# A change to a kernel

A Trainium2 kernel in raw Bass. Each change is traced through the code before it is run; then its result is given, and at the end why.

## The inputs

From the reference program:

~~~python
kernel_name = 'mk_recurrent_d1_jaxref_r4_dee1c3'
_drawn_inputs = setup_inputs
def setup_inputs(seed: int=0):
    np.random.seed(seed)
    _w = jnp.asarray
    def _L0_attn_setup():
        import jax, jax.numpy as jnp
        import numpy as np
        B, S, H = (4, 512, 512)
        key = jax.random.key(seed)
        k1, k2, k3 = jax.random.split(key, 3)
        xav_qkv = float(np.sqrt(6.0 / (H + 3 * H)))
        xav_out = float(np.sqrt(6.0 / (H + H)))
        return {'hidden_states': jax.random.normal(k1, (B, S, H), dtype=jnp.float32), 'w_qkv': jax.random.uniform(k2, (3 * H, H), minval=-xav_qkv, maxval=xav_qkv, dtype=jnp.float32), 'b_qkv': jnp.zeros((3 * H,), dtype=jnp.float32), 'w_out': jax.random.uniform(k3, (H, H), minval=-xav_out, maxval=xav_out, dtype=jnp.float32), 'b_out': jnp.zeros((H,), dtype=jnp.float32)}
    _L0_attn_in = _L0_attn_setup()
    def _L0_ffn_setup():
        import jax, jax.numpy as jnp
        import numpy as np
        TOP_K = 2
        EPS = 1e-06
        key = jax.random.key(seed)
        ks = jax.random.split(key, 5)
        B, S, D, E = (4, 512, 512, 8)
        sd = 1.0 / np.sqrt(D)
        return {'x': jax.random.normal(ks[0], (B, S, D), jnp.float32), 'router_w': jax.random.normal(ks[1], (D, E), jnp.float32) * sd, 'router_b': jnp.zeros((E,), jnp.float32), 'expert_w': jax.random.normal(ks[2], (E, D, D), jnp.float32) * sd, 'expert_b': jnp.zeros((E, D), jnp.float32), 'proj_w': jax.random.normal(ks[3], (D, D), jnp.float32) * sd, 'proj_b': jnp.zeros((D,), jnp.float32), 'norm_w': jnp.ones((D,), jnp.float32)}
    _L0_ffn_in = _L0_ffn_setup()
    _d = {'L0_attn_hidden_states': _L0_attn_in['hidden_states'], 'L0_attn_w_qkv': _L0_attn_in['w_qkv'], 'L0_attn_b_qkv': _L0_attn_in['b_qkv'], 'L0_attn_w_out': _L0_attn_in['w_out'], 'L0_attn_b_out': _L0_attn_in['b_out'], 'L0_ffn_router_w': _L0_ffn_in['router_w'], 'L0_ffn_router_b': _L0_ffn_in['router_b'], 'L0_ffn_expert_w': _L0_ffn_in['expert_w'], 'L0_ffn_expert_b': _L0_ffn_in['expert_b'], 'L0_ffn_proj_w': _L0_ffn_in['proj_w'], 'L0_ffn_proj_b': _L0_ffn_in['proj_b'], 'L0_ffn_norm_w': _L0_ffn_in['norm_w']}
    _x0 = _d['L0_attn_hidden_states']
    _d['L0_attn_hidden_states'] = jax.random.normal(jax.random.fold_in(jax.random.key(seed), 1), (2, 1024, 512), dtype=_x0.dtype)
    del _x0
    return _d
def setup_inputs(seed=0):
    import zlib
    import numpy as np
    out = dict(_drawn_inputs(seed))
    spreads = {'L0_attn_b_qkv': (0.0, 0.1),
     'L0_attn_b_out': (0.0, 0.1),
     'L0_ffn_router_b': (0.0, 0.446),
     'L0_ffn_expert_b': (0.0, 0.8),
     'L0_ffn_proj_b': (0.0, 0.387),
     'L0_ffn_norm_w': (1.0, 0.2)}
    factors = {}
    for name, (base, spread) in spreads.items():
        noise = np.random.default_rng([zlib.crc32(name.encode()), seed]).standard_normal(out[name].shape)
        drawn = base * np.exp(spread * noise) if base else spread * noise
        out[name] = jnp.asarray(drawn.astype(out[name].dtype))
    for name, factor in factors.items():
        out[name] = (out[name] * factor).astype(out[name].dtype)
    return out
~~~

## The kernel

This version passes the check below. Parts that the changes do not touch are left out, as marked.

~~~python
from contextlib import ExitStack
import concourse.bass as bass
from concourse import mybir
P = 128
F32 = mybir.dt.float32
F32R = mybir.dt.float32r
I32 = mybir.dt.int32
ALU = mybir.AluOpType
ACT = mybir.ActivationFunctionType
AX = mybir.AxisListType
ds = bass.ds
LN_EPS = 1e-5
# ... lines 13 to 16 left out
        self.eng, self.sem, self.base, self.k, self.total = eng, sem, 0, 0, 0
# ... lines 18 to 27 left out
def gated_attention_moe(nc, x, w_qkv, b_qkv, w_out_t, b_out, router_w, router_b,
                        expert_w, expert_b, proj_w, proj_b, norm_w, out):
    B, S, D = x.shape
    E = router_w.shape[1]
    T = B * S
    KC = D // P
    G = T // P
    GB = S // P
    QB = 4
    NB = GB // QB
    NP = E + 2
    SLOT_TILES = 2 * T // P + E - 1
    LAST = SLOT_TILES - 1
    EARLY = (2, 0, E - 1, 1)
    LATER = (3, 4, 5, 6, E)
    BY_BUFFER = EARLY + (5, 6)
    SCALE = float(D) ** -0.5
    assert D == KC * P == 512 and GB == NB * QB == 2 * KC and B == 2
    x_v = x.rearrange("b (t p) h -> b p t h", p=P)
    x_g = x.rearrange("b (t p) h -> (b t) p h", p=P)
    out_g = out.rearrange("b (t p) h -> (b t) p h", p=P)
    wqkv_v = w_qkv.rearrange("(w c p) h -> w p c h", w=3, p=P)
    wout_v = w_out_t.rearrange("(c p) n -> p c n", p=P)
    expert_v = expert_w.rearrange("e (p c) f -> e p c f", p=P)
    proj_v = proj_w.rearrange("(c p) f -> p c f", p=P)
    rows_d = nc.dram_tensor("rows_scratch", (SLOT_TILES * P + T, D), F32).ap()
    s_d = nc.dram_tensor("s_scratch", (S, D), F32).ap()
    y_d = nc.dram_tensor("y_scratch", (SLOT_TILES * P, D), F32).ap()
    nw_d = nc.dram_tensor("nw_scratch", (2 * KC, P, D), F32).ap()
    mw_d = nc.dram_tensor("mw_scratch", (2 * KC, P, D), F32).ap()
    rows_g = rows_d.rearrange("(i p) h -> i p h", p=P)
# ... lines 59 to 64 stand in the diff
    U = {}
    for k in ([("v", 0, t) for t in range(GB)]
              + [u for i in range(NB) for u in [("t", 0, i, n) for n in range(KC)]
                 + [("a", 0, QB * i + j) for j in range(QB)]]
              + [("e", i) for i in range(SLOT_TILES)]
              + [("v", 1, t) for t in range(GB)]
              + [("t", 1, 0, n) for n in range(KC)]
              + [("p", p, s) for p in range(2) for s in range(2)]
              + [u for j in range(GB) for u in ([("p", j + 2, 0), ("p", j + 2, 1)] if j + 2 < GB else [])
                 + ([("t", 1, 1, n) for n in range(KC)] if j == QB - 2 else []) + [("a", 1, j)]]):
        U[k] = len(U)
    TU = {}
    for k in ([("c", 0), ("c", 1), ("c", 2)]
              + [u for j in range(GB) for u in [("t", j)] + ([("c", j + 3)] if j + 3 < GB else [])]):
        TU[k] = len(TU)
    with ExitStack() as ctx:
        def sb(name, shape, dt=F32, stack=ctx):
            return stack.enter_context(nc.sbuf_tensor(name, shape, dt))
        def sem(name):
            return ctx.enter_context(nc.semaphore(name))
        def sems(name, n):
            return [sem(f"{name}{i}") for i in range(n)]
        def bank(k):
            return ab[:, U[k] % 2, :]
# ... lines 89 to 95 left out
        yt_own = sb("yt_own", [P, 2, D])
# ... lines 97 to 105 left out
        rw = sb("rw", [P, KC, NP])
        rw_hl = sb("rw_hl", [P, KC, 2, NP], F32R)
        rb_bc = sb("rb_bc", [P, NP])
        sbias = sb("sbias", [P, D])
        w1 = sb("w1", [P, G])
        w2 = sb("w2", [P, G])
        pos1 = sb("pos1", [P, G], I32)
        pos2 = sb("pos2", [P, G], I32)
        texp = sb("texp", [P, SLOT_TILES], I32)
        idv = sb("idv", [P, 1], I32)
        with ExitStack() as a:
            xs = sb("xs", [P, 4, D], F32, a)
        st_h = sb("st_h", [P, 2, KC, P], F32R)
        st_l = sb("st_l", [P, 2, KC, P], F32R)
        with ExitStack() as a:
            nw1 = sb("nw1", [P, 2, KC, D], F32R, a)
        xb = sb("xb", [P, GB, D])
        wraw = xb[:, :, :].rearrange("p (a c) n -> p a c n", a=2)
# ... lines 124 to 130 stand in the diff
            xt_h = sb("xt_h", [P, KC, S], F32R, a)
            xt_l = sb("xt_l", [P, KC, S], F32R, a)
            v_h = sb("v_h", [P, GB, D], F32R, a)
            v_l = sb("v_l", [P, GB, D], F32R, a)
            mw = sb("mw", [P, 2, KC, D], F32R, a)
            t_h = sb("t_h", [P, KC, QB * P], F32R, a)
            t_l = sb("t_l", [P, KC, QB * P], F32R, a)
            pt_h = sb("pt_h", [P, 2, GB, P], F32R, a)
            pt_l = sb("pt_l", [P, 2, GB, P], F32R, a)
            prob = sb("prob", [P, S], F32, a)
            so = sb("so", [P, 2, D], F32, a)
        nw_h, nw_l = nw[:, 0, :, :], nw[:, 1, :, :]
        mw_h, mw_l = mw[:, 0, :, :], mw[:, 1, :, :]
        with ExitStack() as a:
            raw = [sb(f"raw_{n}", [P, KC, D], F32, a) for n in ("q", "k", "v", "o")]
        with ExitStack() as a:
            bt_h = sb("bt_h", [P, KC, QB * P], F32R, a)
            bt_l = sb("bt_l", [P, KC, QB * P], F32R, a)
            xb1 = sb("xb1", [P, GB, D], F32, a)
        xbs = (xb, xb1)
        sent_rows = xb1
        zeros = xn[:, 0:1, :]
        with ExitStack() as a:
            W = sb("W", [P, E, 2, KC, D], F32R, a)
            bias_e = sb("bias_e", [P, E, D], F32, a)
            pw_h = sb("pw_h", [P, KC, D], F32R, a)
# ... lines 157 to 162 stand in the diff
            sb("expert_3_high", [P, KC, D], F32R, a)
            raw_3 = sb("raw_3", [P, KC, D], F32, a)
            sb("expert_4_high", [P, KC, D], F32R, a)
            raw_4 = sb("raw_4", [P, KC, D], F32, a)
            sb("experts_5_to_7", [P, 3, 2, KC, D], F32R, a)
            sb("biases_kept", [P, E, D], F32, a)
            sb("pw_high", [P, KC, D], F32R, a)
            raw_p = sb("raw_p", [P, KC, D], F32, a)
        with ExitStack() as a:
            xt1_h = sb("xt1_h", [P, KC, S], F32R, a)
            xt1_l = sb("xt1_l", [P, KC, S], F32R, a)
            v1_h = sb("v1_h", [P, GB, D], F32R, a)
            v1_l = sb("v1_l", [P, GB, D], F32R, a)
            mw1 = sb("mw1", [P, 2, KC, D], F32R, a)
            t1_h = sb("t1_h", [P, KC, QB * P], F32R, a)
            t1_l = sb("t1_l", [P, KC, QB * P], F32R, a)
            p1_h = sb("p1_h", [P, GB, P], F32R, a)
            p1_l = sb("p1_l", [P, GB, P], F32R, a)
            prob1 = sb("prob1", [P, S], F32, a)
# ... lines 182 to 191 left out
        with ExitStack() as a:
            sb("keys_kept", [P, 2, KC, S], F32R, a)
# ... lines 194 to 196 left out
        rows = (xn[:, 0, :], xn[:, 1, :], xg[:, 0, :], xg[:, 1, :])
        pairs = (xn, xg)
# ... lines 199 to 212 left out
        sc = ctx.enter_context(nc.psum_tensor("sc", [P, 2, 2, 512], F32))
        tp = ctx.enter_context(nc.psum_tensor("tp", [P, 2, KC, P], F32))
        ab = ctx.enter_context(nc.psum_tensor("ab", [P, 2, D], F32))
        vo_in = sems("vo_in", KC)
        qk_in = sems("qk_in", 2)
        vec_in = sem("vec_in")
        rw_in = sem("rw_in")
        x_in = sems("x_in", KC)
        x1_in = sems("x1_in", 2)
# ... lines 222 to 238 left out
        xn_st = sems("xn_st", 4)
# ... lines 240 to 246 left out
        ab_full = sem("ab_full")
        ab_hi = sem("ab_hi")
        ab_read = sem("ab_read")
        s_done = sem("s_done")
        mx = sem("mx")
        exp_done = sem("exp_done")
        ptr_done = sem("ptr_done")
        pt_hi = sem("pt_hi")
        pt_lo = sem("pt_lo")
        so_st = sems("so_st", 2)
        a_done = sem("a_done")
        cnt = sem("cnt")
        cnt_read = sem("cnt_read")
        gate_d = sem("gate_d")
        gate_e = sem("gate_e")
        routed = sem("routed")
        pl = sem("pl")
        zero_set = sem("zero_set")
        zero_in = sem("zero_in")
# ... lines 266 to 272 stand in the diff
        w_lp = sem("w_lp")
        be_in = sems("be_in", E)
        pair_in = sems("pair_in", 2)
        g_t = sem("g_t")
        g_hi = sem("g_hi")
        g_lo = sem("g_lo")
        silu_d = sem("silu_d")
        y_st = sems("y_st", 4)
        nw_in = sem("nw_in")
        mw_in = sem("mw_in")
        vec2_in = sem("vec2_in")
        r0_in = sems("r0_in", 4)
        r1_in = sems("r1_in", 2)
        s0_in = sems("s0_in", 2)
        x0_in = sems("x0_in", 2)
# ... lines 288 to 293 stand in the diff
        tp_lo = sem("tp_lo")
        res0 = sem("res0")
        res1 = sem("res1")
        sq_d = sem("sq_d")
        z_done = sem("z_done")
        r_done = sem("r_done")
        g_done = sem("g_done")
        m0_done = sem("m0_done")
        m1_done = sem("m1_done")
        fin1 = sem("fin1")
        o0_done = sem("o0_done")
        o1_done = sem("o1_done")
        o1_last = sem("o1_last")
        o0_st = sems("o0_st", 4)
        o1_st = sems("o1_st", 2)
        block = ctx.enter_context(nc.Block())
        EARLY_AT = ((0, 1), (0, 3), (1, 0), (1, 3))
        LOOPED = (SLOT_TILES - 1) // 4 * 4
        y_stored = [16 * len(range(h, SLOT_TILES, 4)) for h in range(4)]
        PEEL = E
        FOLDS = (2, 0, 1, 3)
        ROWS = SLOT_TILES + GB
        def home(g):
            return SLOT_TILES + (g + GB if g < GB else g - GB)
        def in_fours(v):
            return v.rearrange("p (q c) -> p q c", c=KC)
        def by_fours(v):
            return v.rearrange("p (c q) -> p q c", c=KC)
        def weights(e):
            return expert_v[e] if e < E else proj_v
        def split_home(e):
            return (W[:, e, 0, :, :], W[:, e, 1, :, :]) if e < E else (pw_h, pw_l)
        def raw_home(e):
            return {3: raw_3, 4: raw_4, E: raw_p}[e][:, :, :]
        def raw_in(e):
# ... lines 329 to 335 stand in the diff
            else:
                to = raw_home(e)
            eng.dma_start(to, weights(e), max_dma_last_dim=4 * D).then_inc(raw_in(e)[0], 16)
        def halves(m):
            e, c = LATER[m // 2], slice(m % 2 * KC // 2, (m % 2 + 1) * KC // 2)
            high, low = (v[:, c, :] for v in split_home(e))
            whole = wraw[:, BY_BUFFER.index(e) % 2, c, :] if e in BY_BUFFER else raw_home(e)[:, c, :]
            return e, whole, high, low
        def lows_done(e):
            return w_lp, 2 * (LATER.index(e) + 1)
        def row_split(i):
            t = i - SLOT_TILES
            if t < 1:
                return st_h[:, i % 2, :, :], st_l[:, i % 2, :, :]
            return xt1_h[:, :, t * P:(t + 1) * P], xt1_l[:, :, t * P:(t + 1) * P]
        def turned(j):
            return (p2_h, p2_l) if j == GB - 2 else (p1_h, p1_l)
        def rsqrt(eng, link, r, v, t):
# ... lines 354 to 394 left out
        def _(sp):
# ... lines 396 to 431 left out
            for j in range(GB):
# ... lines 433 to 444 left out
                sp.wait_ge(ab_read, 2 + U["a", 0, j] + 1)
# ... lines 446 to 495 left out
            sp.wait_ge(ab_full, U["e", LAST] + 1)
# ... lines 497 to 499 left out
            for q in range(4):
                sp.wait_ge(y_st[q], y_stored[q])
            sp.dma_start(pb_bc[:, :], proj_b.rearrange("(a n) -> a n", a=1).to_broadcast([P, D])).then_inc(vec2_in, 16)
            sp.dma_start(nrm_bc[:, :], norm_w.rearrange("(a n) -> a n", a=1).to_broadcast([P, D])).then_inc(vec2_in, 16)
            for p in range(2):
                load_residual(p)
            sp.wait_ge(ab_full, U["v", 1, GB - 1] + 1)
            sp.dma_start(gate1[:, 0:2, :], rows_t[:, home(GB):home(GB + 2), :]).then_inc(r1_in[0], 16)
            for p in range(2, 4):
                load_residual(p)
            sp.dma_start(gate1[:, 2:GB, :], rows_t[:, home(GB + 2):home(GB + 2) + GB - 2, :]).then_inc(r1_in[1], 16)
            for q in range(2):
                sp.wait_ge(so_st[q], 16 + 8 * GB)
            for p in range(2):
                load_s(p)
                load_x0(p)
            sp.wait_ge(g_t, ROWS)
            for j in range(2):
                load_x1(j)
# ... lines 519 to 525 stand in the diff
                sp.wait_ge(o0_done, p + 1)
                sp.dma_start(out_g[p], yy0[:, p % 4, :]).then_inc(o0_st[p % 4], 16)
                if p + 2 < GB:
                    load_x0(p + 2)
                if p >= 1:
                    store_1(p - 1)
                    if p + 1 < GB:
                        load_x1(p + 1)
                if p + 4 < GB:
                    sp.wait_ge(o0_st[p % 4], 16)
                    load_residual(p + 4)
            store_1(GB - 1)
            for q in range(4):
                sp.wait_ge(o0_st[q], 32)
            for q in range(2):
                sp.wait_ge(o1_st[q], 8 * GB)
        @block.gpsimd
        def _(pool):
            link = Chain(pool, pl)
# ... lines 545 to 597 left out
            for m in range(2 * len(LATER)):
                _, whole, high, low = halves(m)
                pool.wait_ge(w_hi, m + 1)
                pool.tensor_tensor(low, whole, high, ALU.subtract).then_inc(w_lp, 1)
# ... lines 602 to 619 left out
                pool.sem_inc(r_done, 1)
            def add_x0(p):
                pool.wait_ge(x0_in[p % 2], 16 * (p // 2 + 1))
                pool.wait_ge(m0_done, p + 1)
                pool.tensor_tensor(yy0[:, p % 4, :], yy0[:, p % 4, :], x0[:, p % 2, :], ALU.add).then_inc(o0_done, 1)
            def add_x1(j):
                pool.wait_ge(xo1_in[j % 2], 16 * (j // 2 + 1))
                pool.wait_ge(m1_done, j + 1)
                pool.tensor_tensor(so1[:, j % 2, :], so1[:, j % 2, :], x1[:, j % 2, :], ALU.add).then_inc(o1_done, 1)
            for q in range(4):
                pool.wait_ge(y_st[q], y_stored[q])
            gather_pair(0)
            h = SLOT_TILES % 2
            pool.wait_ge(g_lo, SLOT_TILES + 1)
            pool.wait_ge(ab_full, U["e", LAST] + 1)
            pool.tensor_copy(xt1_h[:, :, 0:P], st_h[:, h, :, :]).then_inc(first_done, 1)
            pool.tensor_copy(xt1_l[:, :, 0:P], st_l[:, h, :, :]).then_inc(first_done, 1)
            gather_pair(1)
# ... lines 638 to 649 stand in the diff
            add_x0(0)
            inverse_rms(1)
            for j in range(GB):
# ... lines 653 to 659 stand in the diff
                    add_bias_1(j + 3)
                if j + 2 < GB:
                    inverse_rms(j + 2)
                if j + 1 < GB:
                    add_x0(j + 1)
                if j == GB - 2:
                    last = GB - 1
                    pool.wait_ge(xo1_in[last % 2], 16 * (last // 2 + 1))
                    pool.wait_ge(g_done, 2 * GB)
                    link(pool.tensor_tensor(pb_bc[:, :], gate1[:, last, :], sbias[:, :], ALU.mult))
                    pool.tensor_tensor(x1[:, last % 2, :], x1[:, last % 2, :], pb_bc[:, :], ALU.add).then_inc(fin1, 1)
        @block.scalar
        def _(act):
            act.sem_inc(exp_done, 2)
            act.dma_start(bcols[:, :, :], b_qkv).then_inc(vec_in, 16)
            act.dma_start(bo_bc, b_out.rearrange("(a n) -> a n", a=1).to_broadcast([P, D])).then_inc(vec_in, 16)
            def fold_high(n):
                act.wait_ge(fold, n + 1)
                k = n if n < KC else FOLDS[n - KC]
                out, whole = (nw_h if n < KC else mw_h)[:, k, :], sc[:, k // 2, k % 2, :]
                if n >= KC:
                    out, whole = by_fours(out), in_fours(whole)
                nc.scalar.copy(out, whole).then_inc(fold_h, 1)
# ... lines 683 to 692 left out
            def hi(g):
                act.wait_ge(t_done, g + 1)
                high = xt_h[:, :, g * P:(g + 1) * P] if g < GB else bt_h[:, :, g % QB * P:(g % QB + 1) * P]
                nc.scalar.copy(high, tp[:, g % 2, :, :]).then_inc(hi_done, 1)
            def v_hi(b, t):
                act.wait_ge(ab_full, U["v", b, t] + 1)
                nc.scalar.copy((v_h, v1_h)[b][:, t, :], bank(("v", b, t))).then_inc(ab_hi, 1)
            def t_hi(b, i, n):
                act.wait_ge(ab_full, U["t", b, i, n] + 1)
# ... lines 702 to 743 left out
            nc.scalar.copy(lt[0], sc[0:2 * NP, 0, :, :].rearrange("p a n -> p (a n)")).then_inc(lt_out, 1)
            t_hi(0, 0, 0)
            act.wait_ge(rt_done, 3)
            nc.scalar.copy(lt[1], sc[0:2 * NP, 1, :, :].rearrange("p a n -> p (a n)")).then_inc(lt_out, 1)
# ... lines 748 to 760 left out
            def attention_block(i):
# ... lines 762 to 764 left out
                def pt_split(j):
                    act.wait_ge(ptr_done, 1 + QB * i + j + 1)
                    nc.scalar.copy(pt_h[:, j % 2, :, :], tp[:, :, :, :].rearrange("p a c n -> p (a c) n"))\
                        .then_inc(pt_hi, 1)
                for j in range(QB):
                    if j >= 1:
                        pt_split(j - 1)
                    if (i, j) in EARLY_AT:
                        early_high(EARLY_AT.index((i, j)))
                    act.wait_ge(mx, QB * i + j + 1)
                    act.wait_ge(ptr_done, QB * i + j + 1)
                    nc.scalar.activation(prob[:, :], sc[:, j % 2, :, :].rearrange("p a n -> p (a n)"), ACT.Exp,
                                         bias=small[:, 4 + j, 1:2], scale=SCALE,
                                         accum_out=small[:, 4 + j, 2:3]).then_inc(exp_done, 1)
                    if i == 0 and j == 0:
                        act.wait_ge(gate_d, 1)
                        nc.scalar.activation(small[:, 10, :], small[:, 9, :], ACT.Exp).then_inc(gate_e, 1)
# ... lines 782 to 784 left out
            def g_split(i, h, first=False):
                act.wait_ge(g_t, i + 1)
                if not first:
                    act.wait_ge(ab_full, U["e", 0] + i - 1)
                nc.scalar.copy(st_h[:, h, :, :], tp[:, h, :, :]).then_inc(g_hi, 1)
            def silu(i, h):
                act.wait_ge(ab_read, 2 + U["e", 0] + i + 1)
                nc.scalar.activation(yt[h], yt[h], ACT.Silu).then_inc(silu_d, 1)
            def w_high(m):
                e, whole, high, _ = halves(m)
                act.wait_ge(*raw_in(e))
                nc.scalar.copy(high, whole).then_inc(w_hi, 1)
# ... lines 797 to 801 left out
            act.wait_ge(ab_full, U["a", 0, GB - 1] + 1)
            load_raw(act, E)
            w_high(4)
            w_high(5)
            for i in range(PEEL):
                g_split(i + 2, i % 2)
                silu(i, i % 4)
                if i < 4:
                    w_high(i + 6)
            with act.Fori(PEEL // 4, LOOPED // 4) as i:
                for q in range(4):
                    g_split(4 * i + q + 2, q % 2)
                    silu(4 * i + q, q)
            def own_split(i):
                act.wait_ge(g_t, i + 1)
                act.wait_ge(ab_full, U["e", min(i - 2, LAST)] + 1)
                nc.scalar.copy(row_split(i)[0], tp[:, i % 2, :, :]).then_inc(g_hi, 1)
            for i in range(LOOPED, SLOT_TILES):
                if i + 2 < SLOT_TILES:
                    g_split(i + 2, i % 2)
                else:
# ... lines 823 to 839 stand in the diff
                return gate1[:, p, :] if s else yy0[:, p % 4, :]
            def squares(p):
                for s in range(2):
                    act.wait_ge(ab_read, 2 + U["p", p, s] + 1)
                    nc.scalar.activation(sq[:, s, :], summed(p, s), ACT.Square,
                                         accum_out=small[:, 0, 2 * p + s:2 * p + s + 1]).then_inc(sq_d, 1)
            def gate(p):
                act.wait_ge(r_done, p + 1)
                for s in range(2):
                    act.wait_ge(z_done, 2 * p + s + 1)
                    nc.scalar.activation(summed(p, s), summed(p, s), ACT.Silu,
                                         scale=small[:, 2, 2 * p + s:2 * p + s + 1]).then_inc(g_done, 1)
            for t in range(GB):
                if t + 2 < GB:
                    own_split(SLOT_TILES + t + 2)
                v_hi(1, t)
            act.wait_ge(first_done, 2)
            c_split(0)
# ... lines 858 to 878 left out
        def _(dve):
# ... lines 880 to 895 left out
            def lo(g):
# ... lines 897 to 900 left out
                vec.tensor_tensor(low, tp[:, g % 2, :, :], high, ALU.subtract).then_inc(lo_done, 1)
            def read_logits():
                dve.wait_ge(lt_back, 1)
                all_t = tp[:, 0, :, :].rearrange("p c n -> p (c n)")[:, 0:G * 2 * NP]
# ... lines 905 to 917 left out
            def fold_low(n):
# ... lines 919 to 921 left out
                low, whole, high = l[:, k, :], sc[:, k // 2, k % 2, :], h[:, k, :]
                if n >= KC:
                    low, whole, high = by_fours(low), in_fours(whole), by_fours(high)
                vec.tensor_tensor(low, whole, high, ALU.subtract).then_inc(fold_l, 1)
# ... lines 926 to 939 left out
            def choose():
# ... lines 941 to 944 left out
                def best(values, top, last, onehot):
# ... lines 946 to 948 left out
                    link(vec.tensor_reduce(last, wide(0), AX.X, ALU.max))
                    link(vec.tensor_tensor(onehot, rank8[:, :, :], per_token(last), ALU.is_equal))
# ... lines 951 to 959 left out
                for n, m in ((5, 0), (6, 1)):
                    count = tp[:, m, :, :].rearrange("p c n -> p (c n)")[:, 0:G * E]
# ... lines 962 to 964 left out
                src, back = 0, 1
                while back < G:
                    link(vec.tensor_tensor(padded[:, 1 - src, G:2 * G, :], padded[:, src, G:2 * G, :],
                                           padded[:, src, G - back:2 * G - back, :], ALU.add))
                    src, back = 1 - src, 2 * back
# ... lines 970 to 982 left out
                src, back = 0, 1
                while back < E:
                    link(vec.tensor_tensor(starts[:, 1 - src, E:2 * E], starts[:, src, E:2 * E],
                                           starts[:, src, E - back:2 * E - back], ALU.add))
                    src, back = 1 - src, 2 * back
# ... lines 988 to 1003 left out
            def g_low(i, h):
                dve.wait_ge(g_hi, i + 1)
                vec.tensor_tensor(st_l[:, h, :, :], tp[:, h, :, :], st_h[:, h, :, :], ALU.subtract).then_inc(g_lo, 1)
            for t in range(GB):
                if t % 2 == 0:
                    dve.wait_ge(x_in[t // 2], 16)
                last = row_stats(0, t)
            link(last)
# ... lines 1012 to 1021 left out
            for t in range(GB):
# ... lines 1023 to 1025 left out
                if 3 <= t < 7:
                    n = t - 3
                    for k in range(2 * n, 2 * n + 2):
                        if k % (GB // 2) == 0:
                            dve.wait_ge(x1_in[k // (GB // 2)], 16)
                        last = row_stats(1, k)
                    if n == 3:
                        last.then_inc(st1_done, 1)
# ... lines 1034 to 1044 left out
            def turn(i, q, j, first=False):
# ... lines 1046 to 1048 left out
                vec.transpose(tp[:, q % 2, :, :].rearrange("p c (r s) -> p c r s", r=4),
                              rows[q].rearrange("p (r q c) -> p c r q", r=4, c=KC)).then_inc(g_t, 1)
            def row_max(n):
# ... lines 1052 to 1054 left out
                link(vec.tensor_reduce(small[:, at, 0:1], sc[:, n % 2, :, :], AX.XY, ALU.max, negate=True))
# ... lines 1056 to 1058 left out
            def attention_block(i, routing=None, tail=False):
# ... lines 1060 to 1067 left out
                def pt_low(j):
                    dve.wait_ge(pt_hi, QB * i + j + 1)
                    vec.tensor_tensor(pt_l[:, j % 2, :, :], tp[:, :, :, :].rearrange("p a c n -> p (a c) n"),
                                      pt_h[:, j % 2, :, :], ALU.subtract).then_inc(pt_lo, 1)
                def attn_out(j):
                    a = QB * i + j
                    dve.wait_ge(ab_full, U["a", 0, a] + 1)
# ... lines 1075 to 1106 left out
            def add_bias(i, h, first=False):
                e = dve.value_load(texp[0:1, ds(i, 1)], min_val=0, max_val=E - 1)
                dve.wait_ge(ab_full, U["e", 0] + i + 1)
                if not first:
                    dve.wait_ge(y_st[h], 4 * (i - h))
                vec.tensor_tensor(yt[h], ab[:, (U["e", 0] + h) % 2, :],
# ... lines 1113 to 1124 left out
                    turn(4 * i + q + 4, q, i + 1)
            def own_low(i):
                high, low = row_split(i)
                dve.wait_ge(g_hi, i + 1)
                vec.tensor_tensor(low, tp[:, i % 2, :, :], high, ALU.subtract).then_inc(g_lo, 1)
            for i in range(LOOPED, SLOT_TILES):
                add_bias(i, i % 4)
                if i + 2 < SLOT_TILES:
                    g_low(i + 2, i % 2)
                else:
                    own_low(i + 2)
                turn(i + 4, i % 4, i // 4 + 1)
            def combine(p):
                for s in range(2):
                    q = 2 * (p % 2) + s
                    dve.wait_ge(y_in[q], 32 * (p // 2 + 1))
                    vec.scalar_tensor_tensor(y1[:, q, :], y2[:, q, :], w2[:, GB * s + p:GB * s + p + 1], y1[:, q, :],
                                             ALU.mult, ALU.add).then_inc(c_done, 1)
# ... lines 1143 to 1148 stand in the diff
                vec.tensor_tensor(low[:, :, :], tp[:, :, :, :].rearrange("p a c n -> p (a c) n"), high[:, :, :],
                                  ALU.subtract).then_inc(tp_lo, 1)
            def summed(p, s):
                return gate1[:, p, :] if s else yy0[:, p % 4, :]
            def add_product(p, s):
                dve.wait_ge(res1 if s else res0, p + 1)
                dve.wait_ge(ab_full, U["p", p, s] + 1)
                vec.scalar_tensor_tensor(summed(p, s), bank(("p", p, s)), w1[:, GB * s + p:GB * s + p + 1], summed(p, s),
                                         ALU.mult, ALU.add).then_inc(ab_read, 1)
            def weigh(p):
                for s in range(2):
                    dve.wait_ge(sq_d, 2 * p + s + 1)
                    vec.tensor_tensor(summed(p, s), summed(p, s), nrm_bc[:, :], ALU.mult).then_inc(z_done, 1)
            def times_s(p):
                dve.wait_ge(s0_in[p % 2], 16 * (p // 2 + 1))
                dve.wait_ge(g_done, 2 * p + 1)
                vec.tensor_tensor(yy0[:, p % 4, :], yy0[:, p % 4, :], s0[:, p % 2, :], ALU.mult).then_inc(m0_done, 1)
            def attn_fin(j):
                at = 4 + j % QB
                dve.wait_ge(exp_done, 2 + GB + j + 1)
                link(vec.reciprocal(small[:, at, 3:4], small[:, at, 2:3]))
                dve.wait_ge(ab_full, U["a", 1, j] + 1)
# ... lines 1171 to 1173 left out
                if j < GB - 1:
                    vec.scalar_tensor_tensor(so1[:, j % 2, :], bank(("a", 1, j)), small[:, at, 3:4], sbias[:, :],
                                             ALU.mult, ALU.add).then_inc(ab_read, 1)
                    dve.wait_ge(ab_read, 2 + U["a", 1, j] + 1)
# ... lines 1178 to 1190 left out
                if t == 4:
                    combine(0)
            combine(1)
            c_low(0)
            for n in range(KC):
                t_lo(1, 0, n)
            dve.wait_ge(vec2_in, 32)
            add_product(0, 0)
            add_product(0, 1)
            c_low(1)
            combine(2)
            weigh(0)
            row_max(GB)
            add_product(1, 0)
            add_product(1, 1)
            c_low(2)
            times_s(0)
            weigh(1)
# ... lines 1209 to 1217 stand in the diff
                if j == QB - 2:
                    for n in range(KC):
                        t_lo(1, 1, n)
                if j == GB - 2:
                    p_low(j + 1)
                if j + 1 < GB:
                    times_s(j + 1)
                if j + 2 < GB:
# ... lines 1226 to 1231 stand in the diff
                attn_fin(j)
        @block.tensor
        def _(pe):
            def product(dst, lh, ll, rh, rl, start, stop):
                nc.tensor.matmul(dst, lh, rh, start=start, stop=False)
                nc.tensor.matmul(dst, lh, rl, start=False, stop=False)
                return nc.tensor.matmul(dst, ll, rh, start=False, stop=stop)
            def transpose_tile(src, h):
                for c in range(KC):
                    last = nc.tensor.transpose(tp[:, h, c, :], src[:, c * P:(c + 1) * P], ident[:, :])
                return last
            pe.sem_inc(ptr_done, 1)
            def every_fourth(row, n):
                return row.rearrange("p (q c) -> p c q", c=KC)[:, n, :]
            for c in range(KC):
                pe.wait_ge(vo_in[c], 32)
                for n in range(KC):
                    last = nc.tensor.matmul(sc[:, n // 2, n % 2, :], every_fourth(raw[2][:, c, :], n), raw[3][:, c, :],
                                            start=(c == 0), stop=(c == KC - 1))
                    if c == KC - 1:
                        last.then_inc(fold, 1)
# ... lines 1253 to 1255 left out
            def bias_products():
                pe.wait_ge(bc_done, 1)
                for m, (high, low) in enumerate(((wk_h, wk_l), (wq_h, wq_l))):
# ... lines 1259 to 1261 left out
                    for c in range(1, KC):
                        last = nc.tensor.matmul(ab[0:2, m, :], bc_hl[:, m, c, :], high[:, c, :],
                                                start=False, stop=(c == KC - 1))
                last.then_inc(vecs, 1)
# ... lines 1266 to 1271 left out
            def turn(g):
# ... lines 1273 to 1275 left out
                for c in range(KC):
                    last = nc.tensor.transpose(tp[:, g % 2, c, :], every_fourth(xs[:, g % 4, :], c), ident[:, :])
                last.then_inc(t_done, 1)
            def values(b, t):
                pe.wait_ge(ab_read, U["v", b, t] + 1)
                right_h, right_l = (nw_h, nw_l) if b == 0 else (nw1[:, 0, :, :], nw1[:, 1, :, :])
                for c in range(KC):
# ... lines 1283 to 1288 left out
                    last = product(bank(("v", b, t)), left_h, left_l, right_h[:, c, :], right_l[:, c, :],
                                   c == 0, c == KC - 1)
                last.then_inc(ab_full, 1)
            def fold_keys(n):
                for c in range(KC):
                    last = product(sc[:, n // 2, n % 2, :], every_fourth(wq_h[:, c, :], n), every_fourth(wq_l[:, c, :], n),
                                   wk_h[:, c, :], wk_l[:, c, :], c == 0, c == KC - 1)
                last.then_inc(fold, 1)
            def logit_rows(b, m):
                high, low = (xt_h, xt_l) if b == 0 else (bt_h, bt_l)
                keys = slice(m * 512, (m + 1) * 512) if b == 0 else slice(0, 512)
                dst = sc[:, b, m, :]
                for c in range(KC):
                    both = rw_hl[:, c, :, :].rearrange("p a n -> p (a n)")
                    last = nc.tensor.matmul(dst[0:2 * NP, :], both, high[:, c, keys], start=(c == 0),
# ... lines 1304 to 1309 left out
                return last
            def turn_logits():
                pe.wait_ge(lt_out, 2)
                dst = tp[:, 0, :, :].rearrange("p c n -> p (c n)")
                for g in range(G):
                    last = nc.tensor.transpose(dst[:, 2 * NP * g:2 * NP * (g + 1)],
                                               lt[g // GB][:, g % GB * P:(g % GB + 1) * P], ident[0:2 * NP, 0:2 * NP])
                last.then_inc(lt_back, 1)
            def key_weights(b, i, n):
                pe.wait_ge(ab_read, U["t", b, i, n] + 1)
                q = slice(i * (QB * P), (i + 1) * (QB * P))
                left, right = ((mw, mw1)[b], ((xt_h, xt_l), (xt1_h, xt1_l))[b])
                for c in range(KC):
                    w = slice(n * P, (n + 1) * P)
                    last = product(bank(("t", b, i, n)), left[:, 0, c, w], left[:, 1, c, w],
                                   right[0][:, c, q], right[1][:, c, q], c == 0, c == KC - 1)
                last.then_inc(ab_full, 1)
# ... lines 1327 to 1353 left out
            pe.wait_ge(fold_l, KC + 1 + FOLDS.index(2))
# ... lines 1355 to 1357 left out
            pe.wait_ge(fold_l, KC + 1 + FOLDS.index(0))
# ... lines 1359 to 1361 left out
            pe.wait_ge(fold_l, KC + 1 + FOLDS.index(1))
# ... lines 1363 to 1371 left out
            def count_chosen():
                pe.wait_ge(a_done, 1)
                chosen = route[:, 4, :, :].rearrange("p g e -> p (g e)")
                for m, w in enumerate((tri, ones)):
                    dst = tp[:, m, :, :].rearrange("p c n -> p (c n)")[:, 0:G * E]
                    last = nc.tensor.matmul(dst, w[:, :], chosen, start=True, stop=True)
                last.then_inc(cnt, 1)
            def scores(b, j):
# ... lines 1380 to 1382 left out
                pe.wait_ge(exp_done, GB * b + j + 1)
                for c in range(KC):
                    if j % QB == 0:
                        pe.wait_ge(ab_read, 2 + U["t", b, i, c] + 1)
                    for m in range(2):
                        keys = slice(m * 512, (m + 1) * 512)
                        last = product(sc[:, j % 2, m, :], th[:, c, q], tl[:, c, q], kh[:, c, keys], kl[:, c, keys],
                                       c == 0, c == KC - 1)
                last.then_inc(s_done, 1)
            def attend(b, j, ph, pl_, vh, vl):
                pe.wait_ge(ab_read, U["a", b, j] + 1)
                for c in range(GB):
                    last = product(bank(("a", b, j)), ph[:, c, :], pl_[:, c, :], vh[:, c, :], vl[:, c, :],
                                   c == 0, c == GB - 1)
                last.then_inc(ab_full, 1)
            def attention_block(i, route_here=False, tail=False):
                def turn_probs(j):
                    a = QB * i + j
                    pe.wait_ge(exp_done, a + 3)
                    pe.wait_ge(pt_lo, a + 1)
                    transpose_tile(prob[:, 0:KC * P], 0)
                    transpose_tile(prob[:, KC * P:2 * KC * P], 1).then_inc(ptr_done, 1)
# ... lines 1405 to 1417 left out
                turn_probs(0)
                scores(0, QB * i + 2)
                turn_probs(1)
                attend_tile(0)
                scores(0, QB * i + 3)
                turn_probs(2)
                attend_tile(1)
                turn_probs(3)
# ... lines 1426 to 1429 left out
            def expert(i, h):
                e = pe.value_load(texp[0:1, ds(i, 1)], min_val=0, max_val=E - 1)
                pe.wait_ge(g_lo, i + 1)
                pe.wait_ge(ab_read, U["e", 0] + i + 1)
                for c in range(KC):
                    rh = W[:, ds(e, 1), 0, c, :].rearrange("p a n -> p (a n)")
                    rl = W[:, ds(e, 1), 1, c, :].rearrange("p a n -> p (a n)")
                    last = product(ab[:, (U["e", 0] + h) % 2, :], st_h[:, h, c, :], st_l[:, h, c, :], rh, rl,
                                   c == 0, c == KC - 1)
                last.then_inc(ab_full, 1)
# ... lines 1440 to 1452 left out
            for t in range(GB):
                i = SLOT_TILES + t
                pe.wait_ge(g_lo, i + 1)
                values(1, t)
            def turn_comb(p):
                pe.wait_ge(c_done, 2 * p + 2)
                if p == 0:
                    pe.wait_ge(g_lo, ROWS)
                else:
                    pe.wait_ge(tp_lo, TU["c", p])
                q = 2 * (p % 2)
                transpose_tile(y1[:, q, :], 0)
                transpose_tile(y1[:, q + 1, :], 1).then_inc(tp_full, 1)
            def project(p):
                pe.wait_ge(tp_lo, TU["c", p] + 1)
                for s in range(2):
                    pe.wait_ge(ab_read, U["p", p, s] + 1)
                    for c in range(KC):
# ... lines 1471 to 1477 stand in the diff
                transpose_tile(prob1[:, KC * P:2 * KC * P], 1).then_inc(tp_full, 1)
            def attend_late(j):
                high, low = turned(j)
                pe.wait_ge(tp_lo, TU["t", j] + 1)
                attend(1, j, high, low, v1_h, v1_l)
            pe.wait_ge(*lows_done(E))
            turn_comb(0)
            pe.wait_ge(mw_in, 32 * KC)
            pe.wait_ge(first_done, 2)
            for n in range(KC):
                key_weights(1, 0, n)
            project(0)
            turn_comb(1)
            scores(1, 0)
            project(1)
# ... lines 1493 to 1500 stand in the diff
                    for n in range(KC):
                        key_weights(1, 1, n)
                if j + 2 < GB:
# ... lines 1504 to 1511 stand in the diff
    import numpy as np
    import concourse.bacc as bacc
    from concourse.bass_utils import run_bass_kernel_spmd
    a = {k: np.asarray(v) for k, v in inputs.items()}
    x = a["L0_attn_hidden_states"]
    D = x.shape[-1]
    arrays = {
        "x": x,
        "w_qkv": a["L0_attn_w_qkv"],
        "b_qkv": a["L0_attn_b_qkv"].reshape(3, D // P, P).transpose(2, 0, 1),
        "w_out_t": a["L0_attn_w_out"].T,
        "b_out": a["L0_attn_b_out"],
        "router_w": a["L0_ffn_router_w"],
        "router_b": a["L0_ffn_router_b"],
        "expert_w": a["L0_ffn_expert_w"],
        "expert_b": a["L0_ffn_expert_b"],
        "proj_w": a["L0_ffn_proj_w"],
        "proj_b": a["L0_ffn_proj_b"],
# ... lines 1530 to 1533 left out
    args = [nc.dram_tensor(k, v.shape, F32, kind="ExternalInput").ap() for k, v in arrays.items()]
    out = nc.dram_tensor("out", x.shape, F32, kind="ExternalOutput").ap()
# ... lines 1536 to 1538 left out
~~~

## The check

Each version is built for the chip and then run in the instruction-level simulator with its race detector on. The run must end, and the outputs must be finite and agree with the reference within bounds. A version can fail by a data race, a semaphore race, a deadlock, NaN or inf, wrong values, a read of memory that it has not written, or a refusal by the build. The simulator fills memory that was never written with NaN and refuses most reads of bytes that still belong to an earlier tile.

## Change 1, to the kernel above

~~~diff
--- before.py
+++ after.py
@@ -59,6 +59,8 @@
     rows_t = rows_d.rearrange("(i p) h -> p i h", p=P)
     rows_q = rows_d.rearrange("(i r s) (a f) -> i a s r f", r=4, s=32, a=4)
     slots_d = rows_d[0:SLOT_TILES * P, :]
+    p_d = nc.dram_tensor("p_scratch", (GB, P, S), F32).ap()
+    p_q = p_d.rearrange("j (r s) (a f) -> j a s r f", r=4, a=4)
     nw_v, mw_v = (v.rearrange("(a c) p n -> p a c n", a=2) for v in (nw_d, mw_d))
     s_g = s_d.rearrange("(g p) h -> g p h", p=P)
     y_g = y_d.rearrange("(g p) h -> g p h", p=P)
@@ -124,7 +126,7 @@
         gate1 = xb
         nw1_rows = nw1[:, :, :, :].rearrange("p a c n -> p (a c) n").bitcast(F32)
         xn = sb("xn", [P, 2, D])
-        sq = xn
+        quarters1 = xn[:, :, :].rearrange("p a n -> p (a n)")
         with ExitStack() as a:
             sb("raw_qkvo", [P, 4, KC, D], F32, a)
             nw = sb("nw", [P, 2, KC, D], F32R, a)
@@ -157,6 +159,7 @@
             pw_l = sb("pw_l", [P, KC, D], F32R, a)
             xg = sb("xg", [P, 2, D], F32, a)
             yt_so = sb("yt_so", [P, 2, D], F32, a)
+        sq = yt_own
         yt = (yt_own[:, 0, :], yt_own[:, 1, :], yt_so[:, 0, :], yt_so[:, 1, :])
         with ExitStack() as a:
             sb("experts_0_to_2", [P, 3, 2, KC, D], F32R, a)
@@ -266,7 +269,7 @@
         send_in = sems("send_in", GB)
         sent = sems("sent", GB)
         we_in = sems("we_in", 2)
-        own_in = sems("own_in", E + 1)
+        own_in = sems("own_in", 3)
         e_hi = sem("e_hi")
         e_lo = sem("e_lo")
         w_hi = sem("w_hi")
@@ -288,6 +291,9 @@
         xo1_in = sems("xo1_in", 2)
         first_done = sem("first_done")
         y_in = sems("y_in", 4)
+        p1_out = sem("p1_out")
+        p1_in = sem("p1_in")
+        p1_turned = sem("p1_turned")
         c_done = sem("c_done")
         tp_full = sem("tp_full")
         tp_hi = sem("tp_hi")
@@ -329,7 +335,7 @@
             if e in BY_BUFFER:
                 k = BY_BUFFER.index(e)
                 return we_in[k % 2], 16 * (k // 2 + 1)
-            return own_in[e], 16
+            return own_in[(3, 4, E).index(e)], 16
         def load_raw(eng, e):
             if e in BY_BUFFER:
                 to = wraw[:, BY_BUFFER.index(e) % 2, :, :]
@@ -519,7 +525,18 @@
             def store_1(j):
                 sp.wait_ge(*((o1_done, j + 1) if j < GB - 1 else (o1_last, 1)))
                 sp.dma_start(out_g[GB + j], so1[:, j % 2, :]).then_inc(o1_st[j % 2], 16)
+            def pass_on(j):
+                sp.wait_ge(exp_done, 2 + GB + j + 1)
+                sp.dma_start(p_d[j], prob1[:, :], max_dma_last_dim=4 * D).then_inc(p1_out, 16)
+                sp.wait_ge(p1_out, 16 * (j + 1))
+                if j:
+                    sp.wait_ge(p1_turned, j)
+                for a in range(4):
+                    sp.dma_start(quarters1[32 * a:32 * (a + 1), :].rearrange("p (r f) -> p r f", r=4),
+                                 p_q[j, a, :, :, :]).then_inc(p1_in, 16)
             for p in range(GB):
+                if p < GB - 1:
+                    pass_on(p)
                 sp.wait_ge(m0_done, p + 1)
                 if p + 2 < GB:
                     load_s(p + 2)
@@ -638,12 +655,12 @@
             pool.wait_ge(vec2_in, 32)
             add_bias_0(0)
             add_bias_0(1)
-            pool.wait_ge(tp_full, TU["c", 0] + 1)
+            pool.wait_ge(tp_full, 1)
             gather_pair(2)
             add_bias_1(0)
             add_bias_1(1)
             add_bias_0(2)
-            pool.wait_ge(tp_full, TU["c", 1] + 1)
+            pool.wait_ge(tp_full, 2)
             gather_pair(3)
             inverse_rms(0)
             add_bias_1(2)
@@ -653,7 +670,7 @@
                 if j >= 1:
                     add_x1(j - 1)
                 if j + 4 < GB:
-                    pool.wait_ge(tp_full, TU["c", j + 2] + 1)
+                    pool.wait_ge(tp_full, j + 3)
                     gather_pair(j + 4)
                 if j + 3 < GB:
                     add_bias_0(j + 3)
@@ -823,17 +840,26 @@
                     own_split(i + 2)
                 silu(i, i % 4)
             def c_split(p):
-                act.wait_ge(tp_full, TU["c", p] + 1)
+                act.wait_ge(tp_full, p + 1)
                 nc.scalar.copy(st_h[:, :, :, :], tp[:, :, :, :]).then_inc(tp_hi, 1)
             def p_split(j):
-                act.wait_ge(tp_full, TU["t", j] + 1)
+                if j < GB - 1:
+                    act.wait_ge(p1_turned, j + 1)
+                else:
+                    act.wait_ge(tp_full, GB + 1)
+                if 1 <= j != GB - 2:
+                    act.wait_ge(ab_full, U["a", 1, j - 1 if j < GB - 1 else j - 2] + 1)
                 nc.scalar.copy(turned(j)[0][:, :, :], tp[:, :, :, :].rearrange("p a c n -> p (a c) n"))\
                     .then_inc(tp_hi, 1)
             def exp(j):
                 act.wait_ge(mx, GB + j + 1)
                 if j:
-                    act.wait_ge(tp_full, TU["t", j - 1] + 1)
-                nc.scalar.activation(prob1[:, :], sc[:, j % 2, :, :].rearrange("p a n -> p (a n)"), ACT.Exp,
+                    act.wait_ge(p1_out, 16 * j)
+                out, whole = prob1[:, :], sc[:, j % 2, :, :].rearrange("p m n -> p (m n)")
+                if j < GB - 1:
+                    out = out.rearrange("p (a c q) -> p c a q", a=4, q=32)
+                    whole = whole.rearrange("p (c a q) -> p c a q", a=4, q=32)
+                nc.scalar.activation(out, whole, ACT.Exp,
                                      bias=small[:, 4 + j % 4, 1:2], scale=SCALE,
                                      accum_out=small[:, 4 + j % 4, 2:3]).then_inc(exp_done, 1)
             def summed(p, s):
@@ -1143,6 +1169,14 @@
             def c_low(p):
                 dve.wait_ge(tp_hi, TU["c", p] + 1)
                 vec.tensor_tensor(st_l[:, :, :, :], tp[:, :, :, :], st_h[:, :, :, :], ALU.subtract).then_inc(tp_lo, 1)
+            def p_turn(j):
+                dve.wait_ge(p1_in, 64 * (j + 1))
+                dve.wait_ge(tp_lo, TU["t", j])
+                back = quarters1.rearrange("p (r c q) -> p c r q", r=4, q=32)
+                for h in range(2):
+                    last = vec.transpose(tp[:, h, :, :].rearrange("p c (r s) -> p c r s", r=4),
+                                         back[:, h * KC:(h + 1) * KC, :, :])
+                last.then_inc(p1_turned, 1)
             def p_low(j):
                 high, low = turned(j)
                 dve.wait_ge(tp_hi, TU["t", j] + 1)
@@ -1209,9 +1243,11 @@
             row_max(GB + 1)
             for j in range(GB):
                 if j < GB - 2:
-                    p_low(j)
+                    p_turn(j)
                 if j + 3 < GB:
                     combine(j + 3)
+                if j < GB - 2:
+                    p_low(j)
                 if j + 2 < GB:
                     add_product(j + 2, 0)
                     add_product(j + 2, 1)
@@ -1226,6 +1262,7 @@
                     weigh(j + 2)
                     row_max(GB + j + 2)
                 if j == GB - 3:
+                    p_turn(j + 1)
                     p_low(j + 1)
                 if j + 3 < GB:
                     c_low(j + 3)
@@ -1471,7 +1508,7 @@
                         last = product(bank(("p", p, s)), st_h[:, s, c, :], st_l[:, s, c, :], pw_h[:, c, :], pw_l[:, c, :],
                                        c == 0, c == KC - 1)
                     last.then_inc(ab_full, 1)
-            def turn_probs(j):
+            def turn_last_probs(j):
                 pe.wait_ge(exp_done, 2 + GB + j + 1)
                 pe.wait_ge(tp_lo, TU["t", j])
                 transpose_tile(prob1[:, 0:KC * P], 0)
@@ -1493,8 +1530,6 @@
             turn_comb(2)
             scores(1, 1)
             for j in range(GB):
-                if j < GB - 2:
-                    turn_probs(j)
                 if j + 2 < GB:
                     project(j + 2)
                 if j == QB - 2:
@@ -1504,8 +1539,8 @@
                     scores(1, j + 2)
                 if j + 3 < GB:
                     turn_comb(j + 3)
-                if j in (GB - 3, GB - 2):
-                    turn_probs(j + 1)
+                if j == GB - 2:
+                    turn_last_probs(j + 1)
                 attend_late(j)
     return None
 def kernel(**inputs):
~~~

### Trace

1. Hunks in order.
   - DRAM `p_d` (8,128,1024) and its view `p_q` are new.
   - `sq` moves from `xn` to `yt_own`, and `quarters1` becomes a flat view of `xn`.
   - `own_in` shrinks from 9 semaphores to 3, indexed by `(3, 4, E).index(e)`.
   - `p1_out`, `p1_in` and `p1_turned` are new.
   - SP gains `pass_on(p)` for p = 0..6.
   - The Pool and ACT thresholds on `tp_full` are renumbered. `p_split` and `exp` get new waits, and `exp` permutes its output.
   - DVE gains `p_turn` into both `tp` banks, and `p_low` moves behind `combine`.
   - PE loses its prob turns except the one for j = 7.

2. `own_in`. `BY_BUFFER` is (2,0,7,1,5,6), so the experts left are 3, 4 and E = 8, which are exactly the indexed tuple. Semaphores fall by 6 and rise by 3.

3. Layout. `exp` reads key k = 128c + 32a + q and writes column 256a + 32c + q, since "p (a c q) -> p c a q" gives c = 8. Both operands are [P,8,4,32]. The store puts query 32r + s in row 32r + s of `p_d[j]`. `p_q[j, a]` is [32 s, 4 r, 256 f], so partition 32a + s, column 256r + 32c + q holds prob(query 32r+s, key 128c+32a+q). `back` is [p, c, r, q]. Each 32x32 block swaps s with q, giving partition 32a + q, column (c, r, s). That is key 128c + 32a + q against query 32r + s, which is what `ph[:, c, :]` against `vh[:, c, :]` needs. For h = 0 and 1 the shapes are [128,4,4,32] on both sides. The Trainium skill says that VectorE's transpose works in 32x32 blocks, and that is all this layout asks. Output is fp32 in PSUM, 4-byte. For j = 7 the plain layout goes to the PE transpose. `accum_out` adds the same 1024 values.

4. `tp_full` counts. PE now increments in `turn_comb(0..7)` and then `turn_last_probs(7)`: c_p gives p + 1 and the last gives 9 = `GB + 1`. Pool's waits 1, 2 and `j + 3` (3..6) meet c0, c1 and c(j+2). `turn_last_probs` comes at j = 6, after `turn_comb(7)` at j = 4.

5. Are the `tp_lo` numbers still right with `p_low` moved? `TU` runs c0 c1 c2 t0 c3 t1 ... c7(12) t5(13) t6(14) t7(15). DVE issues c_low(0..2), then per trip p_low(j), c_low(j+3). Trip 5 gives t5 and t6, and trip 6 gives t7. The order holds. `p_turn(0)` waits 3, `p_turn(4)` waits 11 and `p_turn(6)` waits 14, each being every earlier low, so both banks are free of readers. ACT's copies precede those lows through `tp_hi`. PE's next write, `turn_comb(j+3)`, waits `TU["c", j+3]`, which includes t_j. No two engines share a `tp` bank.

6. `p1_turned` is raised by the second transpose only. The Trainium skill describes VectorE's queue as strict FIFO, so the first has finished too. `p_low` reads data DVE wrote, but through `tp_hi`, which follows ACT's wait on `p1_turned`; the same-engine read-after-write has a semaphore.

7. `p1_h` and `p1_l` used to be protected because the PE turn followed `attend_late(j-1)`. That order is gone. Now `1 <= j != GB - 2` waits `ab_full` for attend j-1 (j = 1..5), and j = 7 waits for attend 5, the last user of p1. `p_low` inherits this through `tp_hi`. For j = 6, `p2` is fresh; its home is in lines left out. ACT has by then passed `p_split(5)`, which waited for attend 4, hence `key_weights(1,1)`. The old turn at j = 5 additionally followed `project(7)` and `scores(1,7)`. DVE's `p_turn(6)` follows add_product(7) and the last row_max in trip 5, so those products are complete as well.

8. `prob1`. `exp(j)` waits `p1_out` 16j, meaning store j-1 has landed and finished reading. Store j waits `exp_done` 2 + 8 + j + 1. Only one store is in flight, so no count is met early. `exp(7)` waits 112; PE reads it after 18.

9. `quarters1`. Before the loop SP waits `g_t, ROWS`, so all turns from `xn` are complete. The loads follow `p1_out` 16(j+1), so the DRAM read sees landed data. Four DMAs add 64, and `p_turn(j)` waits 64(j+1). Batch j+1 is issued only after `p1_turned` j+1, so partial completions from two batches never mix. The four pieces cover partitions 0..127 and all 1024 columns.

10. `sq` on `yt_own`: can an expert-row store still be reading it? `squares` waits `ab_read` from `add_product`, which follows DVE's `vec2_in` 32; SP issues those DMAs after all `y_st` counts. All stores have finished.

11. Deadlock through SP's order, middle trip: `pass_on(j)` sits after SP trip j-1, which needs `m0_done` j (times_s(j-1), DVE trip j-2), `o0_done` j (add_x0(j-1), Pool trip j-2) and `o1_done` j-1 (add_x1(j-2), after attn_fin(j-2), DVE trip j-2). Pool trip j-2 needs turn_comb(j), from PE trip j-3, and squares(j), after DVE trip j-2's add_product(j). None needs DVE trip j. `p1_turned` j comes from trip j-1.

12. First trip: `pass_on(0)` needs `exp(0)`, after `row_max(GB)` before the loop. SP has already issued residuals 0..3 and x0, s, x1 for 0 and 1. SP trip 0 needs times_s(0) and add_x0(0), both before the loops.

13. Last trips: `p_turn(6)` blocks DVE in trip 5, before attn_fin(5). `pass_on(6)` needs SP trip 5: times_s(5) from trip 4, add_x0(5) from Pool trip 4, store_1(4) from attn_fin(4). It does not need attn_fin(5). `exp(6)` needs row_max from trip 4 and `p1_out` 96 from `pass_on(5)`. Row_max(15) before it needs scores(1,7), which needs exp(5). Then `turn_last_probs` waits 15, which p_low(6) supplies, and `exp(7)` gets 112. The chain ends.

14. ACT's own order is in lines left out. `p_split(j)`'s wait on attend j-1 repeats what PE order imposed before, and `exp(j+1)` needs a row_max that itself follows squares(j+1) and times_s(j), so no ACT order that worked before closes a cycle with SP.

15. Weighing. The riskiest new access is the reuse of `xn` as the landing area, closed by `sp.wait_ge(g_t, ROWS)` and `sp.wait_ge(p1_turned, j)`. The lost PE order on p1 is closed by the new `ab_full` wait. What remains is a hidden late use of `yt_own` or the home of p2, which printed lines do not show. The forecast is a pass.

Verdict before the run: it passes the check (chance of passing: 82 in 100).

### Result

The version passed the check. It also gave the right result on a Trainium2 chip.

## Why change 1 passed

A near version deadlocked:

~~~text
DeadlockException: Deadlock detected!
simulate(): machine quiescent with 8 timeline(s) still parked — deadlock:
  Core 0: PL waits for PE, PE waits for DVE, DVE waits for PL.
  The program has branches, so an instruction said to be still to come may never run.
  Core 0: PL is stuck at I-1124 (RegisterMove, just before kernel.py:623): tp_full (Sem229) is 6 and must be >= 7. PE I-5767 (Matmult, kernel.py:1278) would add 1, but comes 8 instructions after I-5759, where PE is stuck; 2 more instructions would add to it.
[cut]
~~~

From that version to this one:

~~~diff
--- before.py
+++ after.py
@@ -656,10 +656,10 @@
             add_bias_0(0)
             add_bias_0(1)
-            pool.wait_ge(tp_full, TU["c", 0] + 1)
+            pool.wait_ge(tp_full, 1)
             gather_pair(2)
             add_bias_1(0)
             add_bias_1(1)
             add_bias_0(2)
-            pool.wait_ge(tp_full, TU["c", 1] + 1)
+            pool.wait_ge(tp_full, 2)
             gather_pair(3)
             inverse_rms(0)
@@ -671,5 +671,5 @@
                     add_x1(j - 1)
                 if j + 4 < GB:
-                    pool.wait_ge(tp_full, TU["c", j + 2] + 1)
+                    pool.wait_ge(tp_full, j + 3)
                     gather_pair(j + 4)
                 if j + 3 < GB:
~~~

The easiest break is the renumbered Pool wait. PE no longer raises `tp_full` for the probability turns of tiles 0 to 6, so only `turn_comb(0)` to `turn_comb(7)` and `turn_last_probs(7)` do: nine increments. `turn_comb(p)` makes the count p + 1.

In the loop, `gather_pair(j + 4)` reuses the slots of pair j + 2, since `combine` picks them by `p % 2`. It therefore needs `turn_comb(j + 2)`, whose count is j + 3. `pool.wait_ge(tp_full, j + 3)` asks for exactly that.

The near version kept `TU["c", j + 2] + 1`, which still counts the removed turns: 3, 5, 7, 9 for j = 0 to 3. At j = 2 it asks for 7, which means `turn_comb(6)`. `turn_comb(6)` waits for `combine(6)` through `c_done`, and `combine(6)` waits on `y_in` for `gather_pair(6)`, the load that Pool is holding back.

The message gives `tp_full` as 6, needed 7, with PL waiting for PE, PE for DVE and DVE for PL. Its "2 more instructions" fit `turn_comb(7)` and `turn_last_probs(7)`. The semaphores on which PE and DVE are stuck are cut from the message, so those two are likely. The two waits before the loop were 1 and 2 under either form. The rule comes from the code; the message confirms the cycle.

The trace in hindsight. Step 4 decided it: nine increments, Pool waits 1 and 2 and then 3 to 6, each matching the turn that frees the slots; the near run shows what a stale count does there. Recounted: `TU` gives 3, 11 and 14 for the waits of `p_turn(0)`, `p_turn(4)` and `p_turn(6)`, 64 per batch for `p1_in`, 112 for `exp(7)` and 18 for the last turn. Steps 7 and 14 rested partly on left-out lines, the home of `p2` and the order of ACT's calls; step 15 also left open a hidden late use of `yt_own`. The pass settles these for the simulator, and the chip run gave the right result.

To carry over. When a change removes some increments of a shared semaphore, recount every wait on it in every engine, also those whose threshold is computed from a table that still lists the removed events, and check that no wait asks for an event that depends on what the waiter is holding back behind it.
